# A change to a kernel

A Trainium2 kernel in Tile for eight cores. Each change is traced through the code before it is run; then its result is given, and at the end why.

## The inputs

From the reference program:

~~~python
kernel_name = 'mk_sandwich_d1_jaxref_r8_6a41fa'
~~~

The reference program's inputs, by name, type and shape, before any split over the cores:

~~~text
L0_attn_x: bfloat16 [16, 256, 128]
L0_attn_w_q: bfloat16 [128, 128]
L0_attn_b_q: bfloat16 [128]
L0_attn_w_k: bfloat16 [128, 128]
L0_attn_b_k: bfloat16 [128]
L0_attn_w_v: bfloat16 [128, 128]
L0_attn_b_v: bfloat16 [128]
L0_attn_w_o: bfloat16 [128, 128]
L0_attn_b_o: bfloat16 [128]
L0_ffn_gate_w: bfloat16 [32, 128]
L0_ffn_e_bias: bfloat16 [32]
L0_ffn_up_w: bfloat16 [32, 64, 128]
L0_ffn_down_w: bfloat16 [32, 128, 64]
L0_ffn_shared_up_w: bfloat16 [256, 128]
L0_ffn_shared_down_w: bfloat16 [128, 256]
~~~

## The kernel

This version passes the check below.

~~~python
from contextlib import ExitStack
from concourse import dve_ops, mybir
from concourse.masks import make_identity
AF = mybir.ActivationFunctionType
ALU = mybir.AluOpType
BF = mybir.dt.bfloat16
F32 = mybir.dt.float32
CLIP = 6.5
TINY = 1e-30
RS8 = 1.0 / (8.0 ** 0.5)
def input_shard_spec():
    return {"L0_attn_x": (("core_a", "core_b", "hbm"), None, None)}
PR = {
    "router": (0.215, 0.142, 0.535, 0.174),
    "up": (0.381, 0.217, 1.225, 0.734),
    "post": (0.793, 0.198, 1.241, 0.64),
    "misc2": (0.461, 0.732, 1.487, 1.079),
    "misc": (0.855, 0.202, 1.41, 1.12),
    "chain": (0.221, 1.348, 0.281, 0.103),
    "gate": (1.229, 0.445, 0.731, 0.4),
    "gate2": (0.784, 0.784, 1.496, 0.651),
    "flip": (0.66, 1.379, 1.113, 0.404),
    "logits": (0.183, 0.188, 0.23, 0.657),
    "root": (0.368, 0.471, 0.794, 1.267),
    "shared": (0.769, 1.174, 1.208, 0.243),
    "denom": (0.59, 0.916, 0.59, 0.746),
    "residual": (1.14, 0.784, 1.092, 0.141),
    "guard": (0.663, 1.25, 1.335, 0.651),
    "wave": (0.875, 1.173, 1.504, 1.404),
}
ACTU = (3,)
COPYU = (3,)
ZU = (0,)
OFFU = (0, 1, 2)
SPU = (0, 1, 6, 7)
class Emitter:
    slack = 0.0
    def __init__(self, slots):
        self.slots = {k: [0.0] * n for k, n in slots.items()}
        self.held = {}
        self.eng = {}
        self.marks = {}
        self.live = []
    def add(self, prio, gen, at=0.0):
        self.live.append([at, prio, gen, None, ""])
        self._advance(self.live[-1])
    def _advance(self, c):
        try:
            c[3] = next(c[2])
            c[1] = c[3][2].get("prio", c[1])
        except StopIteration:
            self.live.remove(c)
    def _start(self, c):
        eng, dur, o = c[3]
        t = c[0] - (0.06 if eng == c[4] else 0.0)
        if eng != "-":
            t = max(t, self.eng.get(eng, 0.0))
        for m in o.get("after", ()):
            if m not in self.marks:
                return None
            t = max(t, self.marks[m])
        for key, pool in o.get("take", ()):
            free = [v for v in self.slots[pool] if v is not None]
            if not free:
                return None
            t = max(t, min(free))
        return t
    def run(self):
        while self.live:
            best, cand = None, []
            for c in self.live:
                t = self._start(c)
                if t is not None:
                    cand.append((t, c[1], c))
            if cand:
                lo = min(v[0] for v in cand)
                best = min(((v[1], v[0], v[2]) for v in cand if v[0] <= lo + 0.02), key=lambda v: v[:2])
            if best is None:
                raise RuntimeError(f"emission stuck: {[(c[1], c[3]) for c in self.live]} {self.slots} {self.held}")
            _, t, c = best
            if c[3][0] in "AV" and c[3][1] > 0.5:
                for t2, p2, c2 in cand:
                    if c2[3][0] == c[3][0] and p2 < c[1] and t2 < t + self.slack and p2 <= min(v[1] for v in cand if v[2][3][0] == c[3][0] and v[0] < t + self.slack):
                        t, c = t2, c2
                        break
            eng, dur, o = c[3]
            for key, pool in o.get("take", ()):
                i = min((v, i) for i, v in enumerate(self.slots[pool]) if v is not None)[1]
                self.slots[pool][i] = None
                self.held[key] = (pool, i)
            end = t + dur
            self.eng[eng] = end
            for key in o.get("give", ()):
                pool, i = self.held.pop(key)
                self.slots[pool][i] = end + 0.1
            for m in o.get("mark", ()):
                self.marks[m] = end + 0.19
            c[4] = eng
            c[0] = t + 0.02 if o.get("go") else end + (0.0 if eng == "-" else 0.19)
            self._advance(c)
def S(eng, dur, **o):
    return (eng, dur, o)
def kernel(tc, ins, outs):
    nc = tc.nc
    out = outs[0]
    with (
        tc.sbuf_pool(name="const", bufs=1) as cp,
        tc.sbuf_pool(name="work", bufs=4) as wp,
        tc.sbuf_pool(name="pts", bufs=4) as pp4,
        tc.psum_pool(name="ps_s", bufs=2) as ps_s,
        tc.psum_pool(name="ps_m", bufs=3) as ps_m,
        tc.psum_pool(name="ps_a", bufs=1) as ps_a,
        ExitStack() as es,
    ):
        E = mybir.EngineType
        es.enter_context(tc.manual_schedule(engines={E.PE, E.DVE, E.Activation, E.Pool, E.SP}))
        em = Emitter({"mm": 3, "sc": 2, "o": 1, "pt": 4})
        ident = cp.tile([128, 128], BF, name="ident")
        make_identity(nc, ident[:])
        eps = cp.tile([128, 1], F32, name="eps")
        nc.vector.memset(eps[:], 1e-5)
        x = cp.tile([128, 2, 2, 128], BF, name="x")
        nc.sync.dma_start(out=x[:], in_=ins["L0_attn_x"].rearrange("b (p tt) d -> p b tt d", tt=2))
        w4 = [cp.tile([128, 128], BF, name=f"w4_{n}") for n in "qk"]
        brow = [cp.tile([128, 128], BF, name=f"br_{n}") for n in "qkvo"]
        for t in brow[1:]:
            nc.vector.memset(t[:], 0.0)
        nc.scalar.dma_start(out=w4[0][:], in_=ins["L0_attn_w_q"][:, :])
        nc.scalar.dma_start(out=w4[1][:], in_=ins["L0_attn_w_k"][:, :])
        nc.scalar.preload_act_table_set("natural_log_exp_and_others")
        WvT = cp.tile([128, 1, 128], BF, name="WvT")
        WoT = cp.tile([128, 1, 128], BF, name="WoT")
        gateT = cp.tile([128, 1, 32], BF, name="gateT")
        supT = cp.tile([128, 1, 256], BF, name="supT")
        sdnT = cp.tile([128, 2, 128], BF, name="sdnT")
        upT = cp.tile([128, 1, 2048], BF, name="upT")
        dnT = cp.tile([128, 16, 128], BF, name="dnT")
        dn_n = cp.tile([128, 32, 64], BF, name="dn_n")
        nc.gpsimd.dma_start(out=brow[0][0:1, :], in_=ins["L0_attn_b_q"][:].unsqueeze(0))
        nc.gpsimd.dma_start(out=brow[1][0:1, :], in_=ins["L0_attn_b_k"][:].unsqueeze(0))
        nc.gpsimd.dma_start(out=brow[2][0:1, :], in_=ins["L0_attn_b_v"][:].unsqueeze(0))
        nc.gpsimd.dma_start(out=brow[3][0:1, :], in_=ins["L0_attn_b_o"][:].unsqueeze(0))
        nc.sync.dma_start_transpose(out=WvT[:], in_=ins["L0_attn_w_v"][:, :])
        nc.sync.dma_start_transpose(out=WoT[:], in_=ins["L0_attn_w_o"][:, :])
        nc.sync.dma_start_transpose(out=gateT[:], in_=ins["L0_ffn_gate_w"][:, :])
        nc.sync.dma_start_transpose(out=supT[:], in_=ins["L0_ffn_shared_up_w"][:, :])
        nc.sync.dma_start_transpose(out=upT[:], in_=ins["L0_ffn_up_w"].rearrange("e i d -> (e i) d"))
        nc.sync.dma_start_transpose(out=sdnT[:], in_=ins["L0_ffn_shared_down_w"][:, :])
        nc.sync.dma_start(out=dn_n[:], in_=ins["L0_ffn_down_w"].rearrange("e h i -> h e i"))
        nc.sync.dma_start_transpose(out=dnT[:], in_=dn_n[:].rearrange("h e i -> h (e i)"))
        dz = cp.tile([128, 512], BF, name="dz")
        nc.vector.memset(dz[:], 0.0)
        onesrow = cp.tile([128, 128], BF, name="onesrow")
        nc.vector.memset(onesrow[:], 0.0)
        nc.vector.memset(onesrow[0:1, :], 1.0)
        ones1 = cp.tile([128, 1], BF, name="ones1")
        floor = cp.tile([128, 16, 9], BF, name="floor")
        mhalf = cp.tile([128, 1], F32, name="mhalf")
        WqA = cp.tile([128, 4, 32], BF, name="WqA")
        WqB = cp.tile([128, 4, 32], BF, name="WqB")
        WkA = cp.tile([128, 3, 4, 32], BF, name="WkA")
        WkB = cp.tile([128, 4, 32], BF, name="WkB")
        for t in (WqA, WqB, WkA, WkB):
            nc.vector.memset(t[:], 0.0)
        brp = cp.tile([1, 6, 4, 32], BF, name="brp")
        nc.vector.memset(brp[:], 0.0)
        for j in range(3):
            nc.vector.memset(brp[:, 2 + j, :, 24 + j:25 + j], 1.0)
        nc.vector.memset(brp[:, 5, :, 8:9], 1.0)
        shf = [cp.tile([128, 4, 32], BF, name=f"shf{i}") for i in range(2)]
        for i in range(2):
            nc.vector.memset(shf[i][:], 0.0)
            c0, n = ((24, 3), (8, 1))[i]
            nc.vector.memset(shf[i][:, :, c0:c0 + n], -CLIP)
        Va = cp.tile([128, 4, 16, 9], BF, name="Va")
        nc.gpsimd.tensor_copy(out=brp[:, 0, :, 0:24], in_=brow[0][0:1, 0:96].rearrange("o (g y) -> o g y", g=4))
        nc.gpsimd.tensor_copy(out=brp[:, 1, :, 0:8], in_=brow[0][0:1, 96:128].rearrange("o (g y) -> o g y", g=4))
        for j in range(3):
            nc.gpsimd.tensor_copy(
                out=brp[:, 2 + j, :, 8 * j:8 * j + 8],
                in_=brow[1][0:1, 0:96].rearrange("o (g j y) -> o g j y", g=4, j=3)[:, :, j, :])
        nc.gpsimd.tensor_copy(out=brp[:, 5, :, 0:8], in_=brow[1][0:1, 96:128].rearrange("o (g y) -> o g y", g=4))
        for i in range(2):
            c0, n = ((24, 3), (8, 1))[i]
            for base, sign in ((0, 1), (7, -1)):
                nc.gpsimd.affine_select(out=shf[i][:, :, c0:c0 + n], in_=shf[i][:, :, c0:c0 + n], compare_op=ALU.is_ge, fill=0.0,
                                        base=base, pattern=[[-32 * sign, 4], [-8 * sign, n]], channel_multiplier=sign)
        ebias = cp.tile([128, 32], BF, name="ebias")
        nc.gpsimd.dma_start(out=ebias[:], in_=ins["L0_ffn_e_bias"][:].partition_broadcast(128))
        xn = [cp.tile([128, 2, 128], BF, name=f"xn{b}") for b in range(2)]
        xnT = [cp.tile([128, 256], BF, name=f"xnT{b}") for b in range(2)]
        QM = [[cp.tile([128, 4, 256], BF, name=f"QM{i}_{b}") for i in range(2)] for b in range(2)]
        for b in range(2):
            for i in range(2):
                if b:
                    nc.gpsimd.memset(QM[b][i][:], 0.0)
        KM = [[cp.tile([128, 256], BF, name=f"KM{i}_{b}") for i in range(4)] for b in range(2)]
        Wn = cp.tile([128, 128], BF, name="Wn")
        lk = cp.tile([128, 2], F32, name="lk")
        xc = cp.tile([128, 2, 2, 128], F32, name="xc")
        vxe = cp.tile([128, 4], F32, name="vxe")
        mx1 = {}
        bcol = cp.tile([128, 6], F32, name="bcol")
        mine = [cp.tile([128, 258 if b == 0 else 256], BF, name=f"mine{b}") for b in range(2)]
        every = [cp.tile([128, 8, 258 if b == 0 else 256], BF, name=f"every{b}") for b in range(2)]
        groups = [list(range(8))]
        Wl = (WqA[:], WqB[:], WkA[:, 0], WkA[:, 1], WkA[:, 2], WkB[:])
        def heat(dst, n=512):
            nc.tensor.matmul(out=dst[:, 0:n], lhsT=dz[:, 0:128], rhs=dz[:, 0:n], start=True, stop=True)
        def mm(shape, dt=F32):
            return ps_m.tile(shape, dt, name="mm")
        def stats(src_list, tag, fine=True):
            n = len(src_list)
            mv = wp.tile([128, n, 2], F32, name=f"mv_{tag}")
            st = []
            for i, s in enumerate(src_list):
                st.append(wp.tile([128, 6], F32, name=f"st_{tag}{i}"))
                yield S("V", 0.2, go=i < n - 1)
                nc.vector.bn_stats(out=st[i][:], in_=s)
            for i in range(n):
                yield S("V", 0.08, go=i < n - 1)
                nc.vector.bn_aggr(out=mv[:, i, :], in_=st[i][:])
            return mv
        def rstd_of(var, n, tag, act, e=None):
            r = wp.tile([128, n], F32, name=f"rs_{tag}")
            if act:
                l = wp.tile([128, n], F32, name=f"ln_{tag}")
                yield S("A", 0.43)
                nc.scalar.activation(out=l[:], in_=var, func=AF.Ln, bias=eps[:] if e is None else e[:], scale=1.0)
                nc.scalar.activation(out=r[:], in_=l[:], func=AF.Exp, scale=-0.5)
            else:
                ve = wp.tile([128, n], F32, name=f"ve_{tag}")
                yield S("V", 0.07)
                if e is None:
                    nc.vector.tensor_scalar_add(ve[:], var, 1e-5)
                else:
                    nc.vector.tensor_tensor(out=ve[:], in0=var, in1=e[:], op=ALU.add)
                yield S("G", 0.5)
                nc.gpsimd.tensor_tensor(out=r[:], in0=ve[:], in1=mhalf[:, 0:n], op=ALU.pow)
            return r
        def front(b):
            mv = yield from stats([x[:, b, i, :] for i in range(2)], f"l1{b}")
            rstd = yield from rstd_of(mv[:, :, 1], 2, f"l1{b}", True)
            em.marks[f"rstd{b}"] = em.eng["A"]
            em.add(1.9, centre(b, mv), em.eng["V"] + 3.0)
            for i in range(2):
                yield S("V", 0.22, after=["xnT0"] if b else [], go=i == 0, mark=[f"xn{b}{i}"])
                nc.vector.tensor_scalar(out=xn[b][:, i, :], in0=x[:, b, i, :], scalar1=mv[:, i, 0:1],
                                        scalar2=rstd[:, i:i + 1], op0=ALU.subtract, op1=ALU.mult)
            yield S("P", 0.2, take=[(f"xt{b}", "mm")])
            xt = mm([128, 2, 128], BF)
            for i in range(2):
                nc.tensor.transpose(xt[:, i, :], xn[b][:, i, :], ident[:])
            yield S("V", 0.2, give=[f"xt{b}"], mark=[f"xnT{b}"])
            nc.vector.tensor_copy(out=xnT[b][:], in_=xt[:].rearrange("d i p -> d (i p)"))
            if b:
                yield S("-", 0.0, after=["bcol", "v0"])
            for i in (0, 2, 3, 4, 1, 5):
                key = (b, "pj", i)
                yield S("P", 0.14, take=[(key, "mm")], after=["w_q" if i < 2 else "w_k"], go=True)
                pp = mm([128, 256])
                nc.tensor.matmul(out=pp[:], lhsT=Wl[i].rearrange("d g y -> d (g y)"), rhs=xnT[b][:], start=True, stop=True)
                em.add(1 if b == 0 else 0.45, evac_k(b, i, pp, key) if i >= 2 else
                       evac_q(b, i, pp, key, "".join("G" if 4 * i + g in SPU else "V" for g in range(4)) if b else ("VVVA" if i == 0 else "VVVV")), em.eng["P"] + 0.2)
        def centre(b, mv):
            mx1[b] = mv
            yield S("G", 0.18)
            nc.gpsimd.tensor_scalar_add(vxe[:, 2 * b:2 * b + 2], mv[:, :, 1], 1e-5)
            for i in range(2):
                yield S("G", 0.4, mark=[f"xc{b}{i}"])
                nc.gpsimd.tensor_scalar(out=xc[:, b, i, :], in0=x[:, b, i, :], scalar1=mv[:, i, 0:1], scalar2=None, op0=ALU.subtract)
        def centre_wo():
            for t, p in ((WoT[:, 0, :], 128), (brow[3][0:1, :], 1)):
                st = cp.tile([p, 6], F32, name=f"wo_st{p}")
                yield S("V", 0.2)
                nc.vector.bn_stats(out=st[:], in_=t)
                mv = cp.tile([p, 2], F32, name=f"wo_mv{p}")
                yield S("V", 0.08)
                nc.vector.bn_aggr(out=mv[:], in_=st[:])
                yield S("V", 0.13, mark=[f"wo{p}"])
                nc.vector.tensor_scalar(out=t, in0=t, scalar1=mv[:, 0:1], scalar2=None, op0=ALU.subtract)
        def evac_k(b, i, pp, key):
            yield S("V", 0.36, give=[key], mark=[f"qk{b}{i}"], after=["bcol"] + (["qk002"] if b == 0 and i >= 3 else []))
            nc.vector.custom_op(dve_ops.TENSOR_ADD_SAT, out=KM[b][i - 2][:], in0=pp[:],
                                in1=bcol[:, i:i + 1].to_broadcast([128, 256]), s0=CLIP, s1=-CLIP)
        def evac_q(b, i, pp, key, engines):
            aq = wp.tile([128, 256], BF, name="aq")
            yield S("A", 0.38, after=["bcol"] + (["qk003"] if (b, i) == (0, 1) else []))
            nc.scalar.activation(out=aq[:], in_=pp[:], func=AF.Abs, bias=bcol[:, i:i + 1], scale=1.0)
            yield S("P", 0.14)
            nc.tensor.matmul(out=pp[:], lhsT=shf[i][:].rearrange("p g y -> p (g y)"), rhs=aq[:], start=False, stop=True,
                             skip_group_check=True)
            q = wp.tile([128, 256], BF, name="qs")
            yield S("V", 0.39, give=[key])
            nc.vector.tensor_scalar_add(q[:], pp[:], bcol[:, i:i + 1])
            for g in range(4):
                r = slice(32 * g, 32 * g + 32)
                em.add(0.9 if (b, i) == (0, 1) else 0.1, put_q(engines[g], b, i, g, QM[b][i][r, g, :], q[r, :]), em.eng["V"] + 0.15)
        def put_q(e, b, i, g, dst, src):
            yield S(e, after=([f"zq{i}{g // 2}"] if b == 0 else []), dur={"V": 0.14, "A": 0.31, "G": 0.34}[e], mark=[f"qk{b}{i}{g}"])
            if e == "V":
                nc.vector.tensor_copy(out=dst, in_=src)
            elif e == "A":
                nc.scalar.activation(out=dst, in_=src, func=AF.Copy)
            else:
                nc.gpsimd.tensor_copy(out=dst, in_=src)
        def largest(b):
            yield S("P", 0.3, take=[((b, "lk"), "mm")], after=[f"xnT{b}", "Wn", "sc31"])
            pk = mm([128, 2, 128])
            for i in range(2):
                nc.tensor.matmul(out=pk[:, i, :], lhsT=onesrow[:], rhs=brow[1][:], start=True, stop=False)
                nc.tensor.matmul(out=pk[:, i, :], lhsT=xnT[b][:, 128 * i:128 * i + 128], rhs=Wn[:], start=False, stop=True)
            yield S("V", 0.35, give=[(b, "lk")], mark=[f"lk{b}"])
            nc.vector.tensor_reduce(out=lk[:, b:b + 1], in_=pk[:].rearrange("p i e -> p (i e)"), axis=mybir.AxisListType.X,
                                    op=ALU.max, apply_absolute_value=True)
        def natural():
            for j in range(3):
                yield S("G", 0.2, after=["w_k"])
                nc.gpsimd.tensor_copy(out=Wn[:, 0:96].rearrange("d (g j y) -> d g j y", g=4, j=3)[:, :, j, :],
                                      in_=WkA[:, j, :, 8 * j:8 * j + 8])
            yield S("G", 0.2, mark=["Wn"])
            nc.gpsimd.tensor_copy(out=Wn[:, 96:128].rearrange("d (g y) -> d g y", g=4), in_=WkB[:, :, 0:8])
        def vproj(b):
            yield S("P", 0.3, take=[(b, "mm")], after=[f"xnT{b}", "sc01", "zeros"])
            vp = mm([128, 2, 128])
            for i in range(2):
                nc.tensor.matmul(out=vp[:, i, :], lhsT=onesrow[:], rhs=brow[2][:], start=True, stop=False)
                nc.tensor.matmul(out=vp[:, i, :], lhsT=xnT[b][:, 128 * i:128 * i + 128], rhs=WvT[:, 0, :], start=False, stop=True)
            yield S("V", 0.33, give=[b], mark=[f"v{b}"])
            nc.vector.tensor_copy(out=Va[:, 2 * b:2 * b + 2, :, 0:8], in_=vp[:].rearrange("p i (h y) -> p i h y", h=16))
        def weights_q():
            yield S("P", 0.1, take=[("wq", "mm")])
            wt = mm([128, 128], BF)
            nc.tensor.transpose(wt[:], w4[0][:], ident[:])
            yield S("A", 0.13)
            nc.scalar.activation(out=WqA[:, :, 0:24], in_=wt[:, 0:96].rearrange("d (g y) -> d g y", g=4), func=AF.Copy)
            yield S("A", 0.08, give=["wq"], mark=["w_q"])
            nc.scalar.activation(out=WqB[:, :, 0:8], in_=wt[:, 96:128].rearrange("d (g y) -> d g y", g=4), func=AF.Copy)
        def weights_k():
            yield S("P", 0.1, take=[("wk", "mm")])
            wt = mm([128, 128], BF)
            nc.tensor.transpose(wt[:], w4[1][:], ident[:])
            for j in range(3):
                yield S("A", 0.08, after=["rstd0"])
                nc.scalar.activation(
                    out=WkA[:, j, :, 8 * j:8 * j + 8],
                    in_=wt[:, 0:96].rearrange("d (g j y) -> d g j y", g=4, j=3)[:, :, j, :], func=AF.Copy)
            yield S("A", 0.08, give=["wk"], mark=["w_k"])
            nc.scalar.activation(out=WkB[:, :, 0:8], in_=wt[:, 96:128].rearrange("d (g y) -> d g y", g=4), func=AF.Copy)
        def bias():
            yield S("P", 0.3, take=[("bc", "mm")])
            bc_ps = ps_m.tile([128, 16, 9], F32, name="mm")[:, 0, :]
            for i in range(6):
                nc.tensor.matmul(out=bc_ps[:, i:i + 1], lhsT=brp[:, i, :, :].rearrange("o g y -> o (g y)"),
                                 rhs=onesrow[0:1, 0:1], start=True, stop=True)
            yield S("A", 0.07, give=["bc"], mark=["bcol"])
            nc.scalar.copy(out=bcol[:], in_=bc_ps[:, 0:6])
        o_tile, o_bank = {}, {}
        gd = cp.tile([128, 4, 16], F32, name="gd")
        good = cp.tile([1, 1], mybir.dt.int32, name="good")
        opened = ExitStack()
        def guard():
            gm = cp.tile([128, 1], F32, name="gm")
            yield S("V", 0.15, after=[f"gd{u}" for u in range(4)])
            nc.vector.tensor_reduce(out=gm[:], in_=gd[:].rearrange("p u h -> p (u h)"), axis=mybir.AxisListType.X, op=ALU.min)
            lm = cp.tile([128, 1], F32, name="lm")
            yield S("V", 0.08, after=["lk0", "lk1"])
            nc.vector.tensor_tensor(out=lm[:], in0=lk[:, 0:1], in1=lk[:, 1:2], op=ALU.max)
            yield S("V", 0.08)
            nc.vector.tensor_scalar(out=lm[:], in0=lm[:], scalar1=CLIP * 0.98, scalar2=None, op0=ALU.is_le)
            gk = cp.tile([128, 1], BF, name="gk")
            yield S("V", 0.08)
            nc.vector.scalar_tensor_tensor(out=gk[:], in0=gm[:], scalar=TINY, in1=lm[:], op0=ALU.is_ge, op1=ALU.mult)
            yield S("P", 0.1, take=[("gc", "mm")])
            gc = mm([128, 512])
            nc.tensor.matmul(out=gc[0:1, 0:1], lhsT=gk[:], rhs=ones1[:], start=True, stop=True)
            yield S("V", 0.08, give=["gc"], mark=["flag"])
            nc.vector.tensor_copy(out=mine[0][0:1, 256:257], in_=gc[0:1, 0:1])
        def send(cc, b, c, n, k):
            dst = every[b][:, :, c:c + n]
            inc = cc.remote_dma_broadcast_einops(dst, mine[b][:, c:c + n], remote_sem=cc.sems[k], repeat="R p f -> S p R f")
            cc.wait_inc(cc.sems[k], inc, acquire=[dst])
        def store(b):
            (nc.sync if b else nc.scalar).dma_start(out=out.rearrange("(r b) (p tt) d -> b p r (tt d)", b=2, tt=2)[b],
                                                    in_=every[b][:, :, 0:256])
        def share():
            yield S("G", 0.1, after=["z0"])
            cc = opened.enter_context(tc.collective(replica_groups=groups, shared_outs=[t[:] for t in every], sems=3))
            yield S("G", 0.1, after=["mine0", "mine1", "flag"])
            send(cc, 0, 0, 258, 0)
            for i in range(2):
                yield S("G", 0.1, after=[f"mine{2 + i}"])
                send(cc, 1, 128 * i, 128, 1 + i)
        QL = {}
        def true_max():
            nid = cp.tile([128, 128], BF, name="nid")
            nc.vector.tensor_scalar(out=nid[:], in0=ident[:], scalar1=-1.0, scalar2=None, op0=ALU.mult)
            mx = [cp.tile([128, 4, 32], F32, name=f"rowmax{q}") for q in range(2)]
            hi = cp.tile([128, 4, 32], BF, name="maxhi")
            lo = cp.tile([128, 4, 32], BF, name="maxlo")
            for q in range(2):
                nc.vector.memset(mx[q][:], 0.0)
                for b in range(2):
                    QL[b, q] = cp.tile([128, 4, 256], BF, name=f"QL{q}_{b}")
                    nc.vector.memset(QL[b, q][:], 0.0)
            for b in range(2):
                for i in range(6):
                    pp = mm([128, 256])
                    nc.tensor.matmul(out=pp[:], lhsT=Wl[i].rearrange("d g y -> d (g y)"), rhs=xnT[b][:], start=True, stop=True)
                    if i >= 2:
                        nc.vector.tensor_scalar_add(KM[b][i - 2][:], pp[:], bcol[:, i:i + 1])
                    else:
                        for g in range(4):
                            r = slice(32 * g, 32 * g + 32)
                            nc.vector.tensor_scalar_add(QM[b][i][r, g, :], pp[r, :], bcol[r, i:i + 1])
            for u in range(4):
                b, cols = u // 2, slice(128 * (u % 2), 128 * (u % 2) + 128)
                for w in range(4):
                    q, row = (0, 24 + w) if w < 3 else (1, 8)
                    sp = ps_s.tile([128, 4, 256], F32, name="sc")
                    for g in range(4):
                        nc.tensor.matmul(out=sp[:, g, :], lhsT=QM[b][q][:, g, cols], rhs=KM[b][w][:], start=True, stop=True)
                    nc.vector.tensor_reduce(out=mx[q][:, :, row], in_=sp[:], axis=mybir.AxisListType.X, op=ALU.max)
                for q in range(2):
                    nc.vector.tensor_copy(out=hi[:], in_=mx[q][:])
                    nc.vector.tensor_tensor(out=lo[:], in0=mx[q][:], in1=hi[:], op=ALU.subtract)
                    for part in (hi, lo):
                        t = mm([128, 128])
                        nc.tensor.matmul(out=t[:], lhsT=part[:].rearrange("p g y -> p (g y)"), rhs=nid[:], start=True, stop=True)
                        for g in range(4):
                            r = slice(32 * g, 32 * g + 32)
                            if part is hi:
                                nc.vector.tensor_tensor(out=QM[b][q][r, g, cols], in0=QM[b][q][r, g, cols], in1=t[r, :], op=ALU.add)
                            else:
                                nc.vector.tensor_copy(out=QL[b, q][r, g, cols], in_=t[r, :])
        def attention(u):
            b = u // 2
            for w in range(4):
                q = 0 if w < 3 else 1
                yield S("P", 0.53, take=[((u, "sc", w), "sc")], go=True, mark=[f"sc{u}{w}"], after=[f"qk{b}{q}{g}" for g in range(4)] + [f"qk{b}{w + 2}"])
                sp = ps_s.tile([128, 2, 4, 128], F32, name="sc")
                for st in range(2):
                    nc.tensor.matmul(out=sp[:, st], lhsT=KM[b][w][:, 128 * st:128 * st + 128],
                                     rhs=QM[b][q][:, :, 128 * (u % 2):128 * (u % 2) + 128], start=True, stop=not QL)
                    if QL:
                        nc.tensor.matmul(out=sp[:, st], lhsT=KM[b][w][:, 128 * st:128 * st + 128],
                                         rhs=QL[b, q][:, :, 128 * (u % 2):128 * (u % 2) + 128], start=False, stop=True)
                em.add(PR["wave"][u], wave(u, w, sp), em.eng["P"] + 0.15)
        def wave(u, w, sp):
            b = u // 2
            yield S("A", 0.92, take=[((u, "pt", w), "pt")], give=[(u, "sc", w)])
            pt = pp4.tile([128, 2, 4, 128], BF, name="pt")
            nc.scalar.activation(out=pt[:], in_=sp[:], func=AF.Exp, scale=RS8)
            yield S("-", 0.3)
            yield S("P", 0.27 if w == 0 else 0.21, take=[((u, "o"), "o")] if w == 0 else [], after=[f"v{b}"] + ([f"av{u}{w - 1}"] if w else []),
                    give=[(u, "pt", w)], mark=[f"av{u}{w}"])
            if w == 0:
                o_bank[u] = ps_a.tile([128, 512], F32, name="o")
                o_tile[u] = o_bank[u][:, 0:144].rearrange("p (h y) -> p h y", y=9)
                nc.tensor.matmul(out=o_tile[u].rearrange("p h y -> p (h y)"), lhsT=onesrow[:], rhs=floor[:].rearrange("o h y -> o (h y)"),
                                 start=True, stop=True)
            for g in range(4):
                h = 3 * g + w if w < 3 else 12 + g
                for st in range(2):
                    nc.tensor.matmul(out=o_tile[u][:, h, :], lhsT=pt[:, st, g, :], rhs=Va[:, 2 * b + st, h, :],
                                     start=False, stop=True, skip_group_check=True)
        def shared(u, hT, box):
            yield S("P", 0.25, take=[((u, "shp"), "mm")])
            shp = mm([128, 2, 128])
            for c in range(2):
                nc.tensor.matmul(out=shp[:, c, :], lhsT=supT[:, 0, 128 * c:128 * c + 128], rhs=hT[:], start=True, stop=True)
            shr = wp.tile([128, 2, 128], BF, name="shr")
            yield S("A", 0.27, give=[(u, "shp")])
            nc.scalar.activation(out=shr[:], in_=shp[:], func=AF.Relu)
            shH = wp.tile([128, 2, 128], BF, name="shH")
            yield S("G", 0.63)
            nc.gpsimd.tensor_tensor(out=shH[:], in0=shr[:], in1=shr[:], op=ALU.mult)
            yield S("P", 0.2, take=[((u, "fs"), "mm")])
            fs = mm([128, 128])
            for c in range(2):
                nc.tensor.matmul(out=fs[:], lhsT=shH[:, c, :], rhs=sdnT[:, c, :], start=(c == 0), stop=(c == 1))
            fsb = wp.tile([128, 128], F32, name="fsb")
            yield S("A", 0.16, give=[(u, "fs")], mark=[f"fsb{u}"])
            nc.scalar.activation(out=fsb[:], in_=fs[:], func=AF.Copy)
            box["fsb"] = fsb
        def denom(u, sC, box):
            wsel = wp.tile([128, 32], F32, name="wsel")
            ws = wp.tile([128, 1], F32, name="ws")
            yield S("A", 0.2)
            nc.scalar.activation(out=wsel[:], in_=sC[:], func=AF.Square, scale=0.4 ** 0.5, accum_out=ws[:])
            wse = wp.tile([128, 1], F32, name="wse")
            yield S("G", 0.18)
            nc.gpsimd.tensor_scalar_add(wse[:], ws[:], 0.4e-20)
            rw = wp.tile([128, 1], F32, name="rw")
            yield S("V", 0.07, mark=[f"rw{u}"])
            nc.vector.reciprocal(rw[:], wse[:])
            box["rw"] = rw
        def check_den(u, o_ps, rec):
            yield S("V", 0.1, mark=[f"gd{u}"])
            nc.vector.tensor_tensor(out=gd[:, u, :], in0=o_ps[:, :, 8], in1=rec[:], op=ALU.min)
        def covariance(u, y, box):
            cv = wp.tile([128, 1], F32, name="cov")
            yx = wp.tile([128, 128], BF, name="yx")
            yield S("V", 0.27, mark=[f"cov{u}"], after=[f"xc{u // 2}{u % 2}"])
            nc.vector.scalar_tensor_tensor(out=yx[:], in0=y[:], scalar=2.0 / 128, in1=xc[:, u // 2, u % 2, :], op0=ALU.mult, op1=ALU.mult,
                                           accum_out=cv[:])
            box["cov"] = cv
        def free_y(u):
            yield S("-", 0.0, after=[f"w{u}", f"cov{u}"], give=[(u, "y")])
        def free_o(u):
            yield S("-", 0.0, after=[f"ob{u}"] + ([f"gd{u}"] if gd is not None else []), give=[(u, "o")])
        def chain(u):
            act = u in ACTU
            box = {}
            rec = wp.tile([128, 16], F32, name="rec")
            yield S("V", 0.17, after=[f"av{u}3"])
            o_ps = o_tile[u]
            nc.vector.reciprocal(rec[:], o_ps[:, :, 8])
            if gd is not None:
                em.add(0.35 + 0.01 * u, check_den(u, o_ps, rec), em.eng["V"])
            ob = wp.tile([128, 16, 8], BF, name="ob")
            yield S("V", 0.2, mark=[f"ob{u}"])
            nc.vector.tensor_tensor(out=ob[:], in0=o_ps[:, :, 0:8], in1=rec[:].unsqueeze(2).to_broadcast([128, 16, 8]), op=ALU.mult)
            em.marks["freed", u] = 0.0
            em.add(0.2, free_o(u), em.eng["V"])
            yield S("P", 0.1, take=[((u, "ot"), "mm")])
            ot = mm([128, 128], BF)
            nc.tensor.transpose(ot[:], ob[:].rearrange("p h y -> p (h y)"), ident[:])
            oT = wp.tile([128, 128], BF, name="oT")
            yield from copy(u, oT, ot, give=[(u, "ot")])
            yield S("P", 0.15, take=[((u, "y"), "mm")], after=["wo1", "wo128"])
            y = mm([128, 128])
            nc.tensor.matmul(out=y[:], lhsT=onesrow[:], rhs=brow[3][:], start=True, stop=False)
            nc.tensor.matmul(out=y[:], lhsT=oT[:], rhs=WoT[:, 0, :], start=False, stop=True)
            mv2 = yield from stats([y[:]], "l2")
            em.add(0.4, covariance(u, y, box), em.eng["V"])
            rs2 = yield from rstd_of(mv2[:, :, 1], 1, "l2", act)
            w = wp.tile([128, 128], BF, name="w")
            yield S("V", 0.26, mark=[f"w{u}"], after=[f"xc{u // 2}{u % 2}"])
            nc.vector.scalar_tensor_tensor(out=w[:], in0=y[:], scalar=rs2[:], in1=xc[:, u // 2, u % 2, :], op0=ALU.mult, op1=ALU.add)
            em.add(0.2, free_y(u), em.eng["V"])
            em.add(PR["logits"][u], logits(u, w, box), em.eng["V"] + 0.15)
            em.add(PR["residual"][u], residual(u, w, mv2, rs2, box), em.eng["V"] + 0.15)
            a3 = wp.tile([128, 1], F32, name="a3")
            yield S("V", 0.13, after=[f"cov{u}"])
            nc.vector.scalar_tensor_tensor(out=a3[:], in0=mv2[:, 0, 1:2], scalar=rs2[:], in1=box["cov"][:], op0=ALU.mult, op1=ALU.add)
            v3 = wp.tile([128, 1], F32, name="v3")
            yield S("V", 0.13)
            nc.vector.scalar_tensor_tensor(out=v3[:], in0=a3[:], scalar=rs2[:], in1=vxe[:, u:u + 1], op0=ALU.mult, op1=ALU.add)
            em.add(6, eps4(u, v3, box), em.eng["V"] + 0.15)
            rs3 = wp.tile([128, 1], F32, name="rs_l3")
            if act:
                l = wp.tile([128, 1], F32, name="ln_l3")
                yield S("A", 0.34)
                nc.scalar.activation(out=l[:], in_=v3[:], func=AF.Ln)
                nc.scalar.activation(out=rs3[:], in_=l[:], func=AF.Exp, scale=-0.5)
            else:
                yield S("G", 0.5)
                nc.gpsimd.tensor_tensor(out=rs3[:], in0=v3[:], in1=mhalf[:], op=ALU.pow)
            ab = wp.tile([128, 32], F32, name="ab")
            yield S("A", 0.7, after=[f"lg{u}"], prio=PR["router"][u])
            hT, lg, l1 = box["hT"], box["lg"], box["l1"]
            nc.scalar.activation(out=ab[:], in_=lg[:], func=AF.Abs, scale=rs3[:])
            ea = wp.tile([128, 32], F32, name="ea")
            nc.scalar.activation(out=ea[:], in_=ab[:], func=AF.Exp, scale=-1.0)
            l0 = wp.tile([128, 32], F32, name="l0")
            nc.scalar.activation(out=l0[:], in_=ea[:], func=AF.Ln, bias=1.0, scale=1.0)
            nl = wp.tile([128, 32], F32, name="nl")
            yield S("V", 0.16, give=[(u, "lg")], after=[f"l1{u}"])
            nc.vector.scalar_tensor_tensor(out=nl[:], in0=l1[:], scalar=rs3[:], in1=l0[:], op0=ALU.mult, op1=ALU.add)
            sg = wp.tile([128, 32], F32, name="sg")
            yield S("A", 0.12)
            nc.scalar.activation(out=sg[:], in_=nl[:], func=AF.Exp, scale=-1.0)
            ss = wp.tile([128, 32], F32, name="ss")
            em.add(PR["root"][u], root(u, ss, nl), em.eng["A"])
            em.add(PR["shared"][u], shared(u, hT, box), em.eng["A"])
            sc = wp.tile([128, 8, 4], F32, name="scb")
            yield S("V", 0.1)
            nc.vector.tensor_tensor(out=sc[:].rearrange("p g k -> p (g k)"), in0=sg[:], in1=ebias[:], op=ALU.add)
            mx = wp.tile([128, 8, 2], F32, name="mx")
            yield S("V", 0.09)
            nc.vector.tensor_tensor(out=mx[:], in0=sc[:, :, 0:2], in1=sc[:, :, 2:4], op=ALU.max)
            g3 = wp.tile([128, 8, 3], F32, name="g3")
            yield S("V", 0.09)
            nc.vector.tensor_tensor(out=g3[:, :, 1:3], in0=sc[:, :, 0:2], in1=sc[:, :, 2:4], op=ALU.add)
            yield S("V", 0.08)
            nc.vector.tensor_tensor(out=g3[:, :, 0], in0=mx[:, :, 0], in1=mx[:, :, 1], op=ALU.add)
            gs = wp.tile([128, 8], F32, name="gs")
            yield S("V", 0.1)
            nc.vector.tensor_reduce(out=gs[:], in_=g3[:], axis=mybir.AxisListType.X, op=ALU.max)
            g8 = wp.tile([128, 8], F32, name="g8")
            yield S("V", 0.08)
            nc.vector.max(out=g8[:], in_=gs[:])
            mk = wp.tile([128, 32], F32, name="mk")
            yield S("V", 0.16)
            nc.vector.scalar_tensor_tensor(out=mk[:].rearrange("p (g k) -> p g k", g=8),
                                           in0=gs[:].unsqueeze(2).to_broadcast([128, 8, 4]), scalar=g8[:, 3:4],
                                           in1=sc[:], op0=ALU.is_ge, op1=ALU.mult)
            t8 = wp.tile([128, 8], F32, name="t8")
            yield S("V", 0.1)
            nc.vector.max(out=t8[:], in_=mk[:])
            sC = wp.tile([128, 32], F32, name="sC")
            yield S("V", 0.16, after=[f"ss{u}"])
            nc.vector.scalar_tensor_tensor(out=sC[:], in0=mk[:], scalar=t8[:, 5:6], in1=ss[:], op0=ALU.is_ge, op1=ALU.mult)
            em.add(PR["denom"][u], denom(u, sC, box), em.eng["V"] + 0.5)
            HT = [wp.tile([128, 8, 128], BF, name=f"HT{k}") for k in range(2)]
            for k in range(2):
                g = wp.tile([128, 1024], BF, name=f"g{k}")
                if u < 0:
                    for j in range(2):
                        yield S("P", 0.27, take=[((u, "hp", k, j), "mm")], go=True)
                        hp = mm([128, 8, 64])
                        nc.tensor.matmul(out=hp[:].rearrange("p e i -> p (e i)"), lhsT=hT[:],
                                         rhs=upT[:, 0, 1024 * k + 512 * j:1024 * k + 512 * j + 512], start=True, stop=True)
                        em.add(PR["gate"][u], gate(u, k, j, 8, hp, g, sC), em.eng["P"] + 0.15)
                else:
                    yield S("P", 0.53, take=[((u, "hp", k, 0), "sc")], go=True, prio=PR["up"][u])
                    hp = ps_s.tile([128, 16, 64], F32, name="sc")
                    for j in range(2):
                        nc.tensor.matmul(out=hp[:, 8 * j:8 * j + 8, :].rearrange("p e i -> p (e i)"), lhsT=hT[:],
                                         rhs=upT[:, 0, 1024 * k + 512 * j:1024 * k + 512 * j + 512], start=True, stop=True)
                    em.add(PR["gate"][u], gate(u, k, 0, 16, hp, g, sC), em.eng["P"] + 0.15)
                em.add(PR["flip"][u], flip(u, k, g, HT[k]), em.eng["P"])
            for k in range(2):
                yield S("P", 0.55, take=[((u, "f"), "mm")] if k == 0 else [], prio=PR["post"][u],
                        after=[f"HT{u}{k}"] + ([f"fsb{u}", f"rw{u}", f"x1{u}", f"e4{u}"] if k == 0 else []))
                if k == 0:
                    f = mm([128, 128])
                for c in range(8):
                    nc.tensor.matmul(out=f[:], lhsT=HT[k][:, c, :], rhs=dnT[:, 8 * k + c, :], start=(k + c == 0), stop=(k == 1 and c == 7))
            ft = wp.tile([128, 128], F32, name="ft")
            yield S("V", 0.26, give=[(u, "f")])
            nc.vector.scalar_tensor_tensor(out=ft[:], in0=f[:], scalar=box["rw"][:], in1=box["fsb"][:], op0=ALU.mult, op1=ALU.add)
            mv = yield from stats([ft[:]], "l4")
            box["mv4"] = mv
            z = wp.tile([128, 128], F32, name="z4")
            em.add(0.29 + 0.01 * u, centre4(u, z, ft, mv), em.eng["V"] + 0.15)
            rstd = yield from rstd_of(mv[:, :, 1], 1, "l4", act, box["e4"])
            yield S("V", 0.26, after=[f"z{u}"], mark=[f"mine{u}"])
            nc.vector.scalar_tensor_tensor(out=mine[u // 2][:, 128 * (u % 2):128 * (u % 2) + 128], in0=z[:], scalar=rstd[:], in1=box["x1"][:], op0=ALU.mult, op1=ALU.add)
        def centre4(u, z, ft, mv):
            e = "G" if u in ZU else "V"
            yield S(e, 0.6 if e == "G" else 0.2, mark=[f"z{u}"])
            (nc.gpsimd if e == "G" else nc.vector).tensor_scalar(out=z[:], in0=ft[:], scalar1=mv[:, 0, 0:1], scalar2=None, op0=ALU.subtract)
        def root(u, ss, nl):
            yield S("A", 0.12, mark=[f"ss{u}"])
            nc.scalar.activation(out=ss[:], in_=nl[:], func=AF.Exp, scale=-0.5)
        def copy(u, dst, src, **o):
            if u in COPYU:
                yield S("A", 0.17, **o)
                nc.scalar.activation(out=dst[:], in_=src[:], func=AF.Copy)
            else:
                yield S("V", 0.13, **o)
                nc.vector.tensor_copy(out=dst[:], in_=src[:])
        def logits(u, w, box):
            yield S("P", 0.1, take=[((u, "ht"), "mm")])
            ht = mm([128, 128], BF)
            nc.tensor.transpose(ht[:], w[:], ident[:])
            hT = wp.tile([128, 128], BF, name="hT")
            yield from copy(u, hT, ht, give=[(u, "ht")])
            yield S("P", 0.06, take=[((u, "lg"), "mm")], mark=[f"lg{u}"])
            lg = mm([128, 32])
            nc.tensor.matmul(out=lg[:], lhsT=hT[:], rhs=gateT[:, 0, :], start=True, stop=True)
            l1 = wp.tile([128, 32], F32, name="l1")
            box.update(hT=hT, lg=lg, l1=l1)
            yield S("A", 0.08, mark=[f"l1{u}"])
            nc.scalar.activation(out=l1[:], in_=lg[:], func=AF.Relu, scale=-1.0)
        def eps4(u, v3, box):
            e4 = wp.tile([128, 1], F32, name="e4")
            v4 = wp.tile([128, 1], F32, name="v4")
            yield S("G", 0.18)
            nc.gpsimd.tensor_scalar(out=v4[:], in0=v3[:], scalar1=1e-5, scalar2=None, op0=ALU.mult)
            yield S("G", 0.15, mark=[f"e4{u}"])
            nc.gpsimd.tensor_tensor(out=e4[:], in0=v4[:], in1=v3[:], op=ALU.mult)
            box["e4"] = e4
        def residual(u, w, mv2, rs2, box):
            sh = wp.tile([128, 1], F32, name="sh")
            yield S("G", 0.15)
            nc.gpsimd.tensor_tensor(out=sh[:], in0=mv2[:, :, 0], in1=rs2[:], op=ALU.mult)
            s2 = wp.tile([128, 1], F32, name="s2")
            yield S("G", 0.15)
            nc.gpsimd.tensor_tensor(out=s2[:], in0=mx1[u // 2][:, u % 2, 0:1], in1=sh[:], op=ALU.subtract)
            x1 = wp.tile([128, 128], F32, name="x1")
            yield S("G", 0.4, mark=[f"x1{u}"])
            nc.gpsimd.tensor_scalar(out=x1[:], in0=w[:], scalar1=s2[:], scalar2=None, op0=ALU.add)
            box["x1"] = x1
        def gate(u, k, j, n, hp, g, sC):
            e0 = 16 * k + 8 * j
            n_all = n
            if n == 16 and k == 1 and u in OFFU:
                n = 8
                r = wp.tile([128, 8, 64], BF, name="r")
                em.add(PR["gate2"][u], gate2(u, k, hp, g, r, sC), em.eng["P"] + 0.15)
            yield S("V", 0.07 + n * 64 / 960, give=[(u, "hp", k, j)] if n == n_all else [], mark=[f"g{u}{k}{j}", f"g{u}{k}{j + n // 8 - 1}"])
            nc.vector.scalar_tensor_tensor(out=g[:, 512 * j:512 * j + 64 * n].rearrange("p (e i) -> p e i", e=n), in0=hp[:, 0:n, :], scalar=0.0,
                                           in1=sC[:, e0:e0 + n].unsqueeze(2).to_broadcast([128, n, 64]),
                                           op0=ALU.max, op1=ALU.mult)
        def gate2(u, k, hp, g, r, sC):
            yield S("A", 0.5, mark=[f"r{u}"])
            nc.scalar.activation(out=r[:], in_=hp[:, 8:16, :], func=AF.Relu)
            em.add(0.2, free_hp(u, k), em.eng["A"])
            yield S("G", 1.3, mark=[f"g{u}{k}1"])
            nc.gpsimd.tensor_tensor(out=g[:, 512:1024].rearrange("p (e i) -> p e i", e=8), in0=r[:],
                                    in1=sC[:, 16 * k + 8:16 * k + 16].unsqueeze(2).to_broadcast([128, 8, 64]), op=ALU.mult)
        def free_hp(u, k):
            yield S("-", 0.0, after=[f"g{u}{k}0", f"r{u}"], give=[(u, "hp", k, 0)])
        def flip(u, k, g, HTk):
            yield S("P", 0.55, take=[((u, "T", k), "mm")], after=[f"g{u}{k}0", f"g{u}{k}1"])
            t = mm([128, 8, 128], BF)
            for c in range(8):
                nc.tensor.transpose(t[:, c, :], g[:, 128 * c:128 * c + 128], ident[:])
            yield S("A", 0.9, give=[(u, "T", k)], mark=[f"HT{u}{k}"])
            nc.scalar.activation(out=HTk[:], in_=t[:], func=AF.Square)
        def zeros():
            for i in range(2):
                for h in range(2):
                    yield S("V", 0.28, mark=[f"zq{i}{h}"], after=["xn01"] if i else [])
                    nc.vector.memset(QM[0][i][:, 2 * h:2 * h + 2, :], 0.0)
            yield S("V", 0.05, after=["qk002"])
            nc.vector.memset(ones1[:], 1.0)
            yield S("V", 0.05)
            nc.vector.memset(mhalf[:], -0.5)
            yield S("V", 0.2)
            nc.vector.memset(floor[:], 0.0)
            nc.vector.memset(floor[0:1, :, 8:9], TINY / 16)
            yield S("V", 0.05)
            nc.vector.memset(mine[0][:, 256:258], 0.0)
            yield S("V", 0.08, mark=["zeros"])
            nc.vector.memset(Va[:, :, :, 8:9], 1.0)
        def warmup():
            yield S("P", 1.7, take=[("wu", "o")])
            sp = ps_a.tile([128, 512], F32, name="o")
            for j in range(4):
                heat(sp[:])
            while em.eng["P"] < 6.4:
                yield S("P", 0.21 if em.eng["P"] < 4.0 else 0.11)
                heat(sp[:], 256)
            yield S("-", 0.0, give=["wu"])
        def keep_warm_beside_o():
            yield S("-", 0.0, after=["av12"])
            while "ob3" not in em.marks:
                yield S("P", 0.13)
                u = max(o_tile)
                if ("freed", u) not in em.marks:
                    nc.tensor.matmul(out=o_bank[u][:, 256:512], lhsT=dz[:, 0:128], rhs=dz[:, 0:256], start=True, stop=True)
        def keep_warm():
            yield S("P", 0.11, take=[("kw", "o")], after=["av33", "ob3"])
            sp = ps_a.tile([128, 512], F32, name="o")
            heat(sp[:], 256)
            while len(em.live) > 1:
                yield S("P", 0.13)
                heat(sp[:], 256)
        em.add(9, warmup(), 0.3)
        em.add(9, keep_warm(), 8.0)
        em.add(9, keep_warm_beside_o(), 8.0)
        em.add(PR["misc2"][0], zeros(), 4.0)
        em.add(0, front(0), 2.5)
        em.add(1, weights_q(), 2.9)
        em.add(1, weights_k(), 3.55)
        em.add(0.05, bias(), 4.85)
        em.add(PR["misc"][1], vproj(0), 4.0)
        em.add(PR["misc"][2], centre_wo(), 9.5)
        em.add(PR["misc"][0], front(1), 2.6)
        em.add(1.6, vproj(1), 8.0)
        def attn_all():
            for u in range(4):
                yield from attention(u)
        em.add(PR["misc"][3], attn_all(), 5.0)
        for u in range(4):
            em.add(PR["chain"][u], chain(u), 8.0)
        em.add(PR["guard"][0], guard(), 8.0)
        em.add(PR["guard"][1], share(), 8.0)
        em.add(1.7, natural(), 6.0)
        for b in range(2):
            em.add(6, largest(b), 13.0)
        em.run()
        for b in range(2):
            store(b)
        nc.vector.tensor_reduce(out=good[:], in_=every[0][0:1, :, 256], axis=mybir.AxisListType.X, op=ALU.min)
        opened.close()
        count = nc.values_load(good[0:1, 0:1], min_val=0, max_val=128)
        with tc.If(count < 129):
            done, gd = em.marks, None
            em = Emitter({"mm": 3, "sc": 2, "o": 1, "pt": 4})
            em.marks.update({m: 0.0 for m in done if m[:2] in ("qk", "xc", "wo") or m in ("v0", "v1")})
            true_max()
            em.add(0.5, attn_all(), 0.0)
            for u in range(4):
                em.add(PR["chain"][u], chain(u), 0.0)
            em.run()
            with tc.collective(replica_groups=groups, shared_outs=[t[:] for t in every], sems=2) as cc:
                for b in range(2):
                    send(cc, b, 0, 256, b)
            for b in range(2):
                store(b)
~~~

## The check

Each version is built for the chip and then run in the instruction-level simulator with its race detector on. The run must end, and the outputs must be finite and agree with the reference within bounds. A version can fail by a data race, a semaphore race, a deadlock, NaN or inf, wrong values, a read of memory that it has not written, or a refusal by the build. The simulator fills memory that was never written with NaN and refuses most reads of bytes that still belong to an earlier tile. Tile gives a tile its slot at its first write; tiles of one tag take their slots in the order in which the code first writes them, while other ready work may be reordered; a deadlock over slots is found when the kernel is built. The race detector takes semaphore waits and drains, with what follows from them, as order. Queue order serves between TensorE's matmuls and transposes, except in the row-tile case below; on another engine it does not order a compute instruction's write after an earlier compute instruction's read, whatever the distance. It also counts as data races, when nothing orders them, two engines on one PSUM bank and 32-partition quadrant, reads included; two matmuls from different row tiles of one tiling mode into one bank and quadrant; and two Pool instructions in which different Q7 cores both read or both write the same 16 partitions, the cores being counted from each operand's start partition. A wait on an engine's compute instruction covers its earlier compute instructions. Most reads of SBUF or PSUM bytes last written under another tensor's name are refused, padding included.

## Change 1, to the kernel above

~~~diff
--- before.py
+++ after.py
@@ -301,7 +301,7 @@
             if e == "V":
                 nc.vector.tensor_copy(out=dst, in_=src)
             elif e == "A":
-                nc.scalar.activation(out=dst, in_=src, func=AF.Copy)
+                nc.scalar.activation(out=dst, in_=src, func=AF.Copy, scale=100.0)
             else:
                 nc.gpsimd.tensor_copy(out=dst, in_=src)
         def largest(b):
@@ -333,9 +333,9 @@
             wt = mm([128, 128], BF)
             nc.tensor.transpose(wt[:], w4[0][:], ident[:])
             yield S("A", 0.13)
-            nc.scalar.activation(out=WqA[:, :, 0:24], in_=wt[:, 0:96].rearrange("d (g y) -> d g y", g=4), func=AF.Copy)
+            nc.scalar.activation(out=WqA[:, :, 0:24], in_=wt[:, 0:96].rearrange("d (g y) -> d g y", g=4), func=AF.Copy, scale=100.0)
             yield S("A", 0.08, give=["wq"], mark=["w_q"])
-            nc.scalar.activation(out=WqB[:, :, 0:8], in_=wt[:, 96:128].rearrange("d (g y) -> d g y", g=4), func=AF.Copy)
+            nc.scalar.activation(out=WqB[:, :, 0:8], in_=wt[:, 96:128].rearrange("d (g y) -> d g y", g=4), func=AF.Copy, scale=100.0)
         def weights_k():
             yield S("P", 0.1, take=[("wk", "mm")])
             wt = mm([128, 128], BF)
@@ -344,9 +344,9 @@
                 yield S("A", 0.08, after=["rstd0"])
                 nc.scalar.activation(
                     out=WkA[:, j, :, 8 * j:8 * j + 8],
-                    in_=wt[:, 0:96].rearrange("d (g j y) -> d g j y", g=4, j=3)[:, :, j, :], func=AF.Copy)
+                    in_=wt[:, 0:96].rearrange("d (g j y) -> d g j y", g=4, j=3)[:, :, j, :], func=AF.Copy, scale=100.0)
             yield S("A", 0.08, give=["wk"], mark=["w_k"])
-            nc.scalar.activation(out=WkB[:, :, 0:8], in_=wt[:, 96:128].rearrange("d (g y) -> d g y", g=4), func=AF.Copy)
+            nc.scalar.activation(out=WkB[:, :, 0:8], in_=wt[:, 96:128].rearrange("d (g y) -> d g y", g=4), func=AF.Copy, scale=100.0)
         def bias():
             yield S("P", 0.3, take=[("bc", "mm")])
             bc_ps = ps_m.tile([128, 16, 9], F32, name="mm")[:, 0, :]
@@ -481,7 +481,7 @@
                 nc.tensor.matmul(out=fs[:], lhsT=shH[:, c, :], rhs=sdnT[:, c, :], start=(c == 0), stop=(c == 1))
             fsb = wp.tile([128, 128], F32, name="fsb")
             yield S("A", 0.16, give=[(u, "fs")], mark=[f"fsb{u}"])
-            nc.scalar.activation(out=fsb[:], in_=fs[:], func=AF.Copy)
+            nc.scalar.activation(out=fsb[:], in_=fs[:], func=AF.Copy, scale=100.0)
             box["fsb"] = fsb
         def denom(u, sC, box):
             wsel = wp.tile([128, 32], F32, name="wsel")
@@ -648,7 +648,7 @@
         def copy(u, dst, src, **o):
             if u in COPYU:
                 yield S("A", 0.17, **o)
-                nc.scalar.activation(out=dst[:], in_=src[:], func=AF.Copy)
+                nc.scalar.activation(out=dst[:], in_=src[:], func=AF.Copy, scale=100.0)
             else:
                 yield S("V", 0.13, **o)
                 nc.vector.tensor_copy(out=dst[:], in_=src[:])
@@ -779,7 +779,7 @@
         nc.vector.tensor_reduce(out=good[:], in_=every[0][0:1, :, 256], axis=mybir.AxisListType.X, op=ALU.min)
         opened.close()
         count = nc.values_load(good[0:1, 0:1], min_val=0, max_val=128)
-        with tc.If(count < 129):
+        with tc.If(count < 128):
             done, gd = em.marks, None
             em = Emitter({"mm": 3, "sc": 2, "o": 1, "pt": 4})
             em.marks.update({m: 0.0 for m in done if m[:2] in ("qk", "xc", "wo") or m in ("v0", "v1")})
~~~

### Trace

1. The hunks, in order.
 - `put_q`, branch `e == "A"`: scale 100 on the Copy into a slice of `QM[b][i]`.
 - `weights_q`: scale 100 on the two Copies from the `wt` PSUM tile (tag `mm`) into `WqA` and `WqB`.
 - `weights_k`: scale 100 on the Copies into `WkA` (three j) and `WkB`.
 - `shared`: scale 100 on the Copy from `fs` into `fsb`.
 - `copy`: scale 100 where `u in COPYU`, that is u = 3, for `oT` and `hT`.
 - The tail: `tc.If(count < 129)` becomes `count < 128`. No shape, slot, tag, semaphore, take or give changes.

2. Does Copy honour a scale? The Trainium skill's ScalarE page says that an ACTIVATE computes func(scale * in + bias), and that multiplying by a constant also runs on this engine. The skill's page on ScalarE activation tables says too that the compiler gives the Copy id special operand handling, without details. The printed facts support a real factor of 100; some doubt stays. An immediate scale is legal with PSUM and SBUF inputs and bf16 or fp32 outputs, and `scale=RS8` in `wave` is an immediate of the same kind.

3. The tail hunk. `good` is the min over eight ranks of column 256 of `every[0]`. Each value is the matmul `lhsT=gk[:], rhs=ones1[:]`, a count of passing partitions from 0 to 128. Before, `count < 129` held for every possible count, so the second attempt always ran. Now 128 skips it and 0..127 takes it. Are bytes left unwritten when it is skipped? The first `store(b)` for both b stands before the If and writes all of `out` from `every`. The test alone is therefore sound, provided the first attempt is correct whenever the flag is 128.

4. `weights_q` and `weights_k`. `Wl = (WqA[:], WqB[:], WkA[:, 0], ...)` feeds `front` and also `true_max`. With the factor, q and k are both 100 times larger, before biases that are unscaled in `bcol`. Only non-padding columns are scaled, so the shift columns 24..26 of `WqA` stay zero. `natural` copies the scaled `WkA`, `WkB` into `Wn`, so `largest` measures |k| about 100 times too large and `lm <= CLIP * 0.98` should fail. The flag then falls below 128 and the second attempt runs, but it uses the same scaled `Wl`. Scores there are about 10000 times the right ones, and the softmax nearly becomes a one-hot choice. Nothing printed divides the factor back out.

5. The first attempt, by number. The kernel clips k at `CLIP = 6.5`, and the shift -6.5 * sum|q| must keep the denominator above `TINY`; a usual q and k of order 1 is consistent with that, though the input values themselves are not printed. For a head take sum|q| = 6.4 over 8 lanes. After the weight scale, sum|q| = 640.
 - `evac_q` adds `shf` times `aq` into the same PSUM: the shift is about -4160.
 - `q` is BF: near 4160 the spacing of bf16 is 32, so rounding alone is off by up to 16.
 - Without `put_q`'s extra factor this makes a score up to 16 * 0.354 = 5.7 above its bound from the shift's rounding. Exp of that is harmless.

6. `put_q`. For b = 0, i = 0 the engine string is `"VVVA"`, so g = 3 goes through the changed Copy; i = 1 has `"VVVV"` and b = 1 has G and V only. The slice `q[r, :]`, r = 96..127, holds 24 q lanes and the shift rows 24..26. All are multiplied by 100 again.
 - q lanes: about 10000. The shift: about -416000.
 - The rounding error of step 5 is multiplied too: up to 1600. Then the write to bf16 rounds again, spacing 2048 at that size, up to 1024 more.

7. Is the exponent still bounded above? `KM` is clipped in `evac_k` by `TENSOR_ADD_SAT` with s0=CLIP, s1=-CLIP. With k about 100 before the clip, most of its lanes sit at +6.5 or -6.5. The exact bound q·k - 6.5*sum|q| is then 0 for a key whose eight signs match q's, chance about 1/256 per key, with most lanes clipped. There are 256 keys, 256 queries and three heads in group 3 (waves w = 0, 1, 2): several hundred query-heads reach the bound. There the score is pure rounding error, of either sign, hundreds to about two thousand. `func=AF.Exp, scale=RS8` gives an exponent of several hundred where the error is positive. fp32 exp overflows past about 88, and `pt` (BF) has the same exponent range. Inf follows in u = 0, wave 0 of head 9, and in heads 10 and 11.

8. Does any line stop the inf? `floor` only adds a small positive number. The denominator column 8 becomes inf, `rec` becomes 0, and `ob` multiplies inf by 0, which is NaN. `transpose` and the `oT` matmul spread it over y, `bn_stats` and the rest of the chain for u = 0. `gd` takes min(inf, 0) = 0, so the guard fails and the second attempt is taken. `true_max` overwrites `QM[b][i][r, g, :]` from PSUM without the extra factor and subtracts the row's own maximum, split into `hi` and `lo`; that final output may be finite. The inf and NaN have already been produced on the way, however.

9. `shared`. `box["fsb"]` enters `ft = f * rw + fsb` for every u. Routed and shared parts are added before the layer norm, so a factor of 100 on one of them alone changes the normalised direction of ft. This is a wrong value in every unit, finite by itself.

10. `copy` for u = 3. `oT` scaled by 100 meets the unscaled row `brow[3]` in y; `hT` scaled by 100 makes the router logits 100 times larger and the squared expert terms 10000 times larger. The exponentials take non-positive arguments (`nl` is non-negative), and `wse` carries `0.4e-20`, so no new inf is evident here. The values are wrong.

11. Ordering. No instruction is added or removed and no engine changes. The marks `w_q`, `w_k`, `fsb{u}` and `qk{b}{i}{g}` keep their places. Does skipping the If leave a collective unmatched on some rank? `every` column 256 is gathered from all eight ranks and the min is taken over all, so all ranks get the same count; `opened.close()` precedes the read. No race or hang grows from this.

12. Weighing. If Copy applies the scale, the earliest fault is the overflow of Exp in the first unit, made likely by the double factor on group 3 of batch 0, and NaN follows in `ob`. Finite wrong values (steps 4, 9, 10) come later and would be the result if q were much smaller than order 1 or if intermediate inf went unnoticed. A pass needs Copy to ignore its scale. The forecast is that inf or NaN appears first, with wrong values next in rank.

Verdict before the run: it produces NaN or inf (chance of passing: 13 in 100).

### Result

The version produced NaN or inf.

~~~text
concourse.bass_interp.WorkerFailure: Worker process crashed during simulation: 1 (exit code 1), 2 (exit code 1), 3 (exit code 1), 4 (exit code 1), 5 (exit code 1), 6 (exit code 1), 7 (exit code 1), 8 (exit code 1)
Worker 1 raised bass_rust.NonfiniteError: dt.float32@sc_333_set:[[1024, 128], [1, 1024]]_acted has 29 nonfinite elements, 0.022125244140625%
(The other workers' errors are in this exception's `raised`, and on stderr.)
~~~

## Why change 1 failed

Another version passed the same check. Against the failing version (the hunks that bear on the fault; 3 others are left out):

~~~diff
--- before.py
+++ after.py
@@ -301,7 +301,7 @@
             if e == "V":
                 nc.vector.tensor_copy(out=dst, in_=src)
             elif e == "A":
-                nc.scalar.activation(out=dst, in_=src, func=AF.Copy, scale=100.0)
+                nc.scalar.activation(out=dst, in_=src, func=AF.Copy)
             else:
                 nc.gpsimd.tensor_copy(out=dst, in_=src)
         def largest(b):
@@ -333,9 +333,9 @@
             wt = mm([128, 128], BF)
             nc.tensor.transpose(wt[:], w4[0][:], ident[:])
             yield S("A", 0.13)
-            nc.scalar.activation(out=WqA[:, :, 0:24], in_=wt[:, 0:96].rearrange("d (g y) -> d g y", g=4), func=AF.Copy, scale=100.0)
+            nc.scalar.activation(out=WqA[:, :, 0:24], in_=wt[:, 0:96].rearrange("d (g y) -> d g y", g=4), func=AF.Copy)
             yield S("A", 0.08, give=["wq"], mark=["w_q"])
-            nc.scalar.activation(out=WqB[:, :, 0:8], in_=wt[:, 96:128].rearrange("d (g y) -> d g y", g=4), func=AF.Copy, scale=100.0)
+            nc.scalar.activation(out=WqB[:, :, 0:8], in_=wt[:, 96:128].rearrange("d (g y) -> d g y", g=4), func=AF.Copy)
         def weights_k():
             yield S("P", 0.1, take=[("wk", "mm")])
             wt = mm([128, 128], BF)
@@ -344,9 +344,9 @@
                 yield S("A", 0.08, after=["rstd0"])
                 nc.scalar.activation(
                     out=WkA[:, j, :, 8 * j:8 * j + 8],
-                    in_=wt[:, 0:96].rearrange("d (g j y) -> d g j y", g=4, j=3)[:, :, j, :], func=AF.Copy, scale=100.0)
+                    in_=wt[:, 0:96].rearrange("d (g j y) -> d g j y", g=4, j=3)[:, :, j, :], func=AF.Copy)
             yield S("A", 0.08, give=["wk"], mark=["w_k"])
-            nc.scalar.activation(out=WkB[:, :, 0:8], in_=wt[:, 96:128].rearrange("d (g y) -> d g y", g=4), func=AF.Copy, scale=100.0)
+            nc.scalar.activation(out=WkB[:, :, 0:8], in_=wt[:, 96:128].rearrange("d (g y) -> d g y", g=4), func=AF.Copy)
         def bias():
             yield S("P", 0.3, take=[("bc", "mm")])
             bc_ps = ps_m.tile([128, 16, 9], F32, name="mm")[:, 0, :]
~~~

The message names a float32 `sc` tile of 128 by 1024, as an activation result. The fitting instruction is the `func=AF.Exp, scale=RS8` of `wave`: `gate2` reads only half such a tile. 29 of 131072 elements is the printed percentage. Unit and group are not named; likely group 3 of batch 0.

The deciding rule is in the code: `shf` must lower each score by CLIP times sum|q|, so that k clipped at 6.5 keeps the exponent near or below zero. With `scale=100.0` on the q weights the shift is large, and on the k weights most lanes of k sit at the clip, so the bound is reached. `put_q`'s `"VVVA"` copy multiplies q, the shift and its bf16 rounding by 100 again. For sum|q| = 6.4 (assumed) the shift becomes about 416000, with bf16 spacing 2048. Where the error is positive and above about 249 in the score, RS8 brings it past 88 and Exp passes float32's limit.

Dropping the scale in `put_q`, `weights_q` and `weights_k` cures this. The passing kernel had plain copies there.

On a chip the harm is real, though not run: the ScalarE page gives func(scale * in + bias). The guard would send the core to the second attempt, which reuses the scaled `Wl` and writes wrong values.

The trace in hindsight. The forecast was right. Steps 6 and 7 decided it: the doubled factor on group 3, clipped keys, and Exp past 88. Recounted, 6.5 * 640 is 4160 with spacing 32, and 416000 has spacing 2048; both agree with the trace. 

The result settles step 2's doubt in the simulator: Copy does apply its scale. The input size in step 5 was a guess, and the message leaves unit and head open. The NaN in `ob` and the second attempt of step 8 were not run, since the workers stopped at the activation.

The finite fault of step 4 is gone from the passing version with the scales on the q and k weights. The run shown does not test steps 9 and 10, since the workers stopped at the activation.

To carry over. When a scale is added to copies that feed an exponential bounded by a precomputed shift, recount the shift's bf16 rounding at the new size and check whether a clipped operand now reaches the bound.
